# A change to a kernel

A Trainium2 kernel in Tile. Each change is traced through the code before it is run; then its result is given, and at the end why.

## The inputs

From the reference program:

~~~python
kernel_name = 'mk_adj_preln_d2_adj_512_122af1'
def setup_inputs(seed: int = 0):
    np.random.seed(seed)
    _w = jnp.asarray
    def _rec_inputs():
        import jax
        import jax.numpy as jnp
        _gk = jax.random.key(seed)
        x = -0.0002928 + 1 * jax.random.normal(jax.random.fold_in(_gk, 1), (3327, 512), jnp.float32)
        _a = jax.random.bernoulli(jax.random.fold_in(_gk, 2), 0.00480914, (3327, 3327))
        _a = jnp.logical_or(_a, jnp.swapaxes(_a, -1, -2))
        _a = jnp.logical_or(_a, jnp.eye(3327, dtype=bool))
        _af = _a.astype(jnp.float32)
        _af = _af * jax.random.uniform(jax.random.fold_in(_gk, 3), (3327, 3327), jnp.float32, 0.05, 5.41998)
        adj = _af
        return x, adj
    x, adj = _rec_inputs()
    def _L0_gnn_setup():
        import jax, jax.numpy as jnp
        import numpy as np
        N = 8192
        D = 512
        key = jax.random.key(seed)
        ks = jax.random.split(key, 6)
        s = 1.0 / np.sqrt(D)
        return {'x': jax.random.normal(ks[0], (N, D), jnp.float32), 'spatial_encoding': jax.random.normal(ks[1], (N, N), jnp.float32), 'edge_encoding': jax.random.normal(ks[2], (N, N), jnp.float32), 'Wq': jax.random.normal(ks[3], (D, D), jnp.float32) * s, 'bq': jnp.zeros((D,), jnp.float32), 'Wk': jax.random.normal(ks[4], (D, D), jnp.float32) * s, 'bk': jnp.zeros((D,), jnp.float32), 'Wv': jax.random.normal(ks[5], (D, D), jnp.float32) * s, 'bv': jnp.zeros((D,), jnp.float32)}
    _L0_gnn_all = _L0_gnn_setup()
    _L0_gnn_in = {k: v for k, v in _L0_gnn_all.items() if k in ('Wq', 'bq', 'Wk', 'bk', 'Wv', 'bv', )}
    del _L0_gnn_all
    def _L1_gnn_setup():
        import jax, jax.numpy as jnp
        import numpy as np
        N = 4096
        D_IN = 512
        D_OUT = 512
        key = jax.random.key(seed)
        k1, k2, k3 = jax.random.split(key, 3)
        X = jax.random.normal(k1, (N, D_IN), dtype=jnp.float32)
        A = jax.random.uniform(k2, (N, N), dtype=jnp.float32)
        W = jax.random.normal(k3, (D_OUT, D_IN), dtype=jnp.float32) * (1.0 / np.sqrt(D_IN))
        return {'X': X, 'A': A, 'W': W}
    _L1_gnn_all = _L1_gnn_setup()
    _L1_gnn_in = {k: v for k, v in _L1_gnn_all.items() if k in ('W', )}
    del _L1_gnn_all
    return {
        "x": x,
        "adj": adj,
        "L0_gnn_Wq": _L0_gnn_in["Wq"],
        "L0_gnn_bq": _L0_gnn_in["bq"],
        "L0_gnn_Wk": _L0_gnn_in["Wk"],
        "L0_gnn_bk": _L0_gnn_in["bk"],
        "L0_gnn_Wv": _L0_gnn_in["Wv"],
        "L0_gnn_bv": _L0_gnn_in["bv"],
        "L1_gnn_W": _L1_gnn_in["W"],
    }
~~~

## The kernel

This version passes the check below. Parts that the changes do not touch are left out, as marked.

~~~python
import itertools
import math
from contextlib import ExitStack, contextmanager
import concourse.bass as bass
import concourse.tile as tile
from concourse import mybir
from concourse.masks import make_identity
from concourse._compat import with_exitstack
F32 = mybir.dt.float32
AF = mybir.ActivationFunctionType
ALU = mybir.AluOpType
AX = mybir.AxisListType
P = 128
BW = 512
EPS = 1e-5
LOWEST = -3.4028234e38
SMALL, LARGE, RATIO = 1e-20, 1e20, 1024.0
ORDER = ("p5", "p1", "p6", "p7", "p2", "p3", "p4")
B_OF = {"p1": "B11", "p2": "B21", "p3": "B22", "p4": "T4", "p5": "T1", "p6": "T2", "p7": "T3"}
A_OF = {"p1": "A11", "p2": "A12", "p3": "S4", "p4": "A22", "p5": "S1", "p6": "S2", "p7": "S3"}
SUMS = ("S3", "S1", "S2", "S4")
HALF = 13
PAIRS = 6
STRIPS = (0, 14)
HT = (7, 6)
H = tuple(n * P for n in HT)
Q = tuple(n * P // 2 for n in HT)
@with_exitstack
def graph_layers_kernel(
    ctx: ExitStack,
    tc: tile.TileContext,
# ... lines 32 to 39 left out
    out: bass.AP,
    bad: bass.AP,
):
    nc = tc.nc
    N = out.shape[0]
    NP, D = x.shape
    DC = D // P
    NT = NP // P
    scale = 1.0 / math.sqrt(D)
    E = D // 2
    def pieces(n):
        m = n - n % 16
        return [(0, m), (m, n)] if m and m < n else [(0, n)]
    def store(dst, src, n):
        for a, z in pieces(n):
            nc.gpsimd.dma_start(dst[a:z], src[a:z])
    arena = ctx.enter_context(tc.tile_pool(name="arena", bufs=1))
    banks = ctx.enter_context(tc.tile_pool(name="banks", bufs=1, space=bass.MemoryType.PSUM))
    def large(k, shape, name):
        return arena.tile(shape, F32, name=name, tag=f"large{k}")
    def mid(k, shape, name):
        return arena.tile(shape, F32, name=name, tag=f"mid{k}")
    def half(k, shape, name):
        return arena.tile(shape, F32, name=name, tag=f"half{k}")
    def bank(k, name):
        return banks.tile([P, BW], F32, name=name, tag=f"bank{k}")
    def ring(*slots):
        turn = itertools.cycle(slots)
        def take(shape, name):
            kind, k = next(turn)
            return kind(k, shape, name)
        return take
    @contextmanager
    def in_order(*engines):
        traced = nc.cur_bb.bb.instructions
        before = traced[-1]
        yield
        begin = next(k for k in reversed(range(len(traced))) if traced[k] is before) + 1
        last = {}
        for ins in traced[begin:]:
            if ins.engine in engines:
                if ins.engine in last:
                    tc.add_manual_dep(ins, last[ins.engine].name,
                                      mybir.DependencyInfo(mybir.DependencyClass.NoSync, mybir.DependencyReason.DATA),
                                      reason="in_order")
                last[ins.engine] = ins
    const = ctx.enter_context(tc.tile_pool(name="const", bufs=1))
    dram = ctx.enter_context(tc.tile_pool(name="dram", bufs=1, space=bass.MemoryType.DRAM))
    small = ctx.enter_context(tc.tile_pool(name="small", bufs=4))
    ident = const.tile([P, P], F32, name="ident")
    make_identity(nc, ident)
    mhalf = const.tile([P, 1], F32, name="mhalf")
    nc.vector.memset(mhalf, -0.5)
    ones = const.tile([P, 1], F32, name="ones")
    nc.vector.memset(ones, 1.0)
    pad = const.tile([P, 1], F32, name="pad")
# ... lines 96 to 99 left out
    padding = const.tile([P, 1], F32, name="padding")
    nc.vector.tensor_scalar(padding, pad, -1e-3, None, op0=ALU.mult)
    bq_sb = const.tile([P, DC], F32, name="bq_sb")
    nc.sync.dma_start(bq_sb, bq)
    tot = const.tile([P, NT], F32, name="tot")
    E_AT = {"A12": 0, "A22": 1, "A11": 2, "S1": 3, "S3": 4, "S2": 5, "S4": 6}
    qd = dram.tile([P, DC, NP], F32, name="qd")
    pd = [[dram.tile([P, len(E_AT), H[s]], F32, name=f"p{s}_{t}") for t in range(HALF)] for s in range(2)]
    sumd = [[dram.tile([P, len(SUMS), H[s]], F32, name=f"sum{s}_{t}") for t in range(HALF)] for s in range(2)]
    totd = dram.tile([1, NP], F32, name="totd")
    x1d = [dram.tile([P, D], F32, name=f"x1d{i}") for i in range(NT)]
    rowd = [[dram.tile([P, D], F32, name=f"row{g}_{i}") for i in range(NT)] for g in range(3)]
    t2d = [[dram.tile([P, 4, P], F32, name=f"t2{g}_{t}") for t in range(PAIRS + 1)] for g in range(3)]
    def four_sums(o, g):
        nc.vector.tensor_add(o[:, 0:2], g[:, 0:4:3], g[:, 1:2].to_broadcast([P, 2, g.shape[-1]]))
        nc.vector.tensor_add(o[:, 2], o[:, 1], g[:, 0])
        nc.vector.tensor_add(o[:, 3], o[:, 2], g[:, 2])
    def four_differences(b):
        yield nc.vector.tensor_sub(b[4], b[0], b[1])
        yield nc.vector.tensor_add(b[5], b[3], b[4])
        yield nc.vector.tensor_sub(b[6], b[1], b[3])
        yield nc.vector.tensor_sub(b[7], b[2], b[5])
    def diagonal(a, r0, c0):
        lo, hi = max(r0, c0), min(r0 + P, c0 + a.shape[-1])
        return (slice(lo - c0, hi - c0), ident[:, lo - r0 : hi - r0]) if lo < hi else None
    def norm(src):
        st = small.tile([P, 6], F32, name="st")
        nc.vector.bn_stats(st, src)
        mv = small.tile([P, 2], F32, name="mv")
        nc.vector.bn_aggr(mv, st)
        ve = small.tile([P, 1], F32, name="ve")
        nc.vector.tensor_scalar(ve, mv[:, 1:2], EPS, None, op0=ALU.add)
        rstd = small.tile([P, 1], F32, name="rstd")
        nc.gpsimd.tensor_tensor(rstd, ve, mhalf, op=ALU.pow)
        def bias():
            nb = small.tile([P, 1], F32, name="nb")
            nc.vector.scalar_tensor_tensor(nb, mv[:, 0:1], -1.0, rstd, op0=ALU.mult, op1=ALU.mult)
            return nb
        return rstd, bias
    PACKS = ((0, 4), (4, 3), (7, 3), (10, 3))
    TURN = (1, 2, 0, 3)
    A = {"m1": 0, "p2": 1, "p4": 2, "p5": 3, "p6": 4, "p7": 5, "p3": 6}
    B = {"m1": 0, "p2": 2, "p3": 3, "p5": 4, "p6": 5, "p7": 6, "p4": 7}
    hp = [large(k, [P, 7, 2, n * P], f"hp{k}") for k, (_, n) in enumerate(PACKS)]
    def h_of(t, product, c):
        k = next(k for k, (a, n) in enumerate(PACKS) if a <= t < a + n)
        o = (t - PACKS[k][0]) * P
        return hp[k][:, A[product], c, o : o + P]
    def psum_ring(*ks):
        turn = itertools.cycle(ks)
        return lambda name: bank(next(turn), name)
    x_bank, y_bank, z_bank, tp_bank = psum_ring(0, 1), psum_ring(2, 3), psum_ring(4, 5), psum_ring(6, 7)
    class Chain:
        before = None
        def __init__(self, product, first, more, last):
            X, Y, Z = x_bank("X"), y_bank("Y"), z_bank("Z")
# ... lines 156 to 167 left out
            more(3, Y)
            def rest():
                product(Y, "p4", False)
                first(2, Y, 1)
                last()
            Chain.before = rest
        @staticmethod
        def finish():
            if Chain.before:
                Chain.before()
            Chain.before = None
    x_ring = ring(*((mid, k) for k in range(10, 15)), (half, 13), (half, 14))
    n_ring = ring(*((mid, k) for k in range(4)))
    def load_x(i, queue=nc.sync):
        xt = x_ring([P, D], "xt")
        queue.dma_start(xt, x[i * P : (i + 1) * P])
        return xt
    order = [(k, t + y * HALF) for k in TURN for t in range(PACKS[k][0], sum(PACKS[k])) for y in range(2)]
    first = {i: load_x(i, nc.scalar) for _, i in order[:6]}
    def blocks(slots, name):
        return [b[:, k] for b in (half(j, [P, 2, 2, E], name) for j in slots) for k in range(2)]
    w_q, w_k = ([half(k, [P, 2, D], name) for k in slots] for name, slots in (("wq", (0, 1)), ("wk", (2, 3))))
    for c in range(DC):
        for w, src in ((w_q, wq), (w_k, wk)):
            nc.sync.dma_start(w[c // 2][:, c % 2], src[c * P : (c + 1) * P])
    M = blocks(range(4, 8), "M")
    u = const.tile([P, DC], F32, name="u")
    ps = [bank(k, "mm") for k in range(DC)]
# ... lines 196 to 231 left out
    def project_q(k):
# ... lines 233 to 235 left out
        def chain(o):
            def product(ps, name, start):
                for c in range(2):
                    nc.tensor.matmul(ps[:, :w], M[B[name]][:, c, o * P : (o + 1) * P], hp[k][:, A[name], c],
                                     start=start and c == 0, stop=c == 1, skip_group_check=True)
            def first(j, ps, sign):
                d = 2 * (j % 2) + o
                nc.scalar.activation(qs[j][:, o, :w], ps[:, :w], AF.Identity, bias=u[:, d : d + 1], scale=float(sign))
            def more(j, ps):
                nc.vector.tensor_add(qs[j][:, o, :w], qs[j][:, o, :w], ps[:, :w])
            def last():
                if o == 1:
                    for j in range(4):
                        y, z = divmod(j, 2)
                        i = (y * HALF + a) * P
                        nc.gpsimd.dma_start(qd[:, 2 * z : 2 * z + 2, i : i + w], qs[j][:, :, :w])
# ... lines 252 to 265 left out
    def queries(n):
        s, q = groups[n]
        wd = Q[s]
        qt = [half(k, [P, 2, Q[0]], "qt")[:, :, :wd] for k in q_slots[n % 2][:4]]
        for k in range(2):
            for y in range(2):
                c = STRIPS[s] * P + y * H[s] + q * wd
                nc.sync.dma_start(qt[2 * k + y], qd[:, 2 * k : 2 * k + 2, c : c + wd])
        return qt
    def more_queries(n, qt):
        wd = Q[groups[n][0]]
        qt += [half(k, [P, 2, Q[0]], "qt")[:, :, :wd] for k in q_slots[n % 2][4:]]
        for _ in four_differences(qt):
            yield
        nc.scalar.mul(qt[0], qt[0], -1.0)
        yield
    def adjacency(s, q, t):
        wd, c = Q[s], q * Q[s]
        g = [take([P, 2, Q[0]], f"g{k}")[:, :, :wd] for k, take in enumerate(g_rings)]
        for k in range(2):
            r0, c0 = (k * HALF + t) * P, STRIPS[s] * P
            src = adjT[r0 : r0 + P, c0 : c0 + 2 * H[s]].rearrange("p (y w) -> p y w", y=2)
            nc.sync.dma_start(g[k], src[:, :, c : c + wd])
        return g
    class Pair:
        def __init__(self, n, t):
            self.n, self.t = n, t
            self.s, self.q = groups[n]
            self.wd, self.c = Q[self.s], self.q * Q[self.s]
            self.g = adjacency(self.s, self.q, t)
        def to(self, dst):
            return dst[self.s][self.t][:, :, self.c : self.c + self.wd]
        def sum_of_adjacency(self, m):
# ... lines 299 to 310 left out
        def multiply(self, qt):
            wd, g = self.wd, self.g
            a = [g[0][:, 0], g[0][:, 1], g[1][:, 0], g[1][:, 1]]
            def product(ps, name, start):
                for k in range(2):
                    nc.tensor.matmul(ps[:, :wd], h_of(self.t, name, k), qt[B[name]][:, k], start=start and k == 0,
                                     stop=k == 1, skip_group_check=True)
            def first(n, ps, sign):
                nc.vector.scalar_tensor_tensor(a[n], a[n], 2.0, ps[:, :wd], op0=ALU.mult,
                                               op1=ALU.add if sign > 0 else ALU.subtract)
                if n == 2:
                    nc.scalar.activation(g[1], g[1], AF.Exp, **({"bias": pad} if self.t == HALF - 1 else {}))
                    nc.gpsimd.dma_start(self.to(pd)[:, 0:2], g[1])
                beside[{0: 0, 3: 1, 1: 3, 2: 4}[n]]()
            def more(n, ps):
                nc.vector.tensor_add(a[n], a[n], ps[:, :wd])
                if n == 1:
                    nc.scalar.activation(g[0], g[0], AF.Exp)
                beside[{0: 2, 1: 5, 3: 6}[n]]()
            Chain(product, first, more, lambda: None)
        def s3(self):
            self.e = e_ring([P, 2, Q[0]], "e")[:, :, : self.wd]
            nc.vector.tensor_add(self.e[:, 0], self.g[0][:, 0], self.g[0][:, 1])
        def s1(self):
            s1 = self.g[0][:, 1]
            nc.vector.tensor_add(s1, s1, self.g[1][:, 1])
            nc.gpsimd.dma_start(self.to(pd)[:, 2:4], self.g[0])
        def s2(self):
            nc.vector.tensor_add(self.e[:, 1], self.g[0][:, 0], self.g[0][:, 1])
            nc.gpsimd.dma_start(self.to(pd)[:, 4:6], self.e)
        def s4(self):
            self.last = fours[:, self.t % 2, : self.wd]
            nc.vector.tensor_add(self.last, self.e[:, 1], self.g[1][:, 0])
            nc.gpsimd.dma_start(self.to(pd)[:, 6], self.last)
        def gather(self, m):
            if self.t == 0 and m == 0:
                Pair.acc = acc_ring([P, 2, Q[0]], "acc")[:, :, : self.wd]
            acc, new = Pair.acc, self.last if m else self.g[0][:, 1]
            if self.t == 0:
                nc.scalar.copy(acc[:, m], new)
            else:
                nc.vector.tensor_add(acc[:, m], acc[:, m], new)
        def total(self, m, own=None):
            if self.t < HALF - 1:
                return
            acc, ps = Pair.acc, own or tp_bank("tot")
            nc.tensor.matmul(ps[:1, : self.wd], ones, acc[:, m], start=True, stop=True)
            row = acc[:1, m]
            if m == 0:
                nc.vector.tensor_copy(row, ps[:1, : self.wd])
            else:
                nc.vector.tensor_sub(row, ps[:1, : self.wd], acc[:1, 0])
            c0 = (STRIPS[self.s] + (1 - m) * HT[self.s]) * P + self.c
            nc.gpsimd.dma_start(totd[:, c0 : c0 + self.wd], row)
    pairs = {}
    fours = mid(12, [P, 2, Q[0]], "s4")
    steps = [(n, t) for n in range(len(groups)) for t in range(HALF)]
    def fetch(k):
        if k < len(steps):
            pairs[k] = Pair(*steps[k])
    def beside_of(k):
        def on(j, what, *args):
            if 0 <= j < len(steps):
                getattr(pairs[j], what)(*args)
        def difference():
            if k < len(steps) and steps[k][1] >= 6:
                next(more_of, None)
# ... lines 378 to 411 left out
    def totals():
        for m in range(2):
            pairs[len(steps_of_scores) - 1].total(m, bank(ROLE["p8"], "tot"))
        nc.sync.dma_start(tot, totd[0].rearrange("(i p) -> p i", p=P))
    steps_of_scores = steps
    ROLE = {"p1": 0, "p6": 2, "p7": 4, "p5": 6, "p2": 7, "p3": 1, "p4": 5, "p8": 3}
    def seven():
        return {r: bank(ROLE[r], r) for r in ("p1", "p6", "p7", "p5", "p2", "p3", "p4")}
    verdict = []
    def judge():
        if N < NP:
            other = small.tile([P, 1], F32, name="other")
            nc.vector.tensor_sub(other, tot[:, NT - 2 : NT - 1], tot[:, NT - 1 :])
            nc.vector.scalar_tensor_tensor(tot[:, NT - 1 :], other, padding, tot[:, NT - 1 :], op0=ALU.mult, op1=ALU.add)
        within = small.tile([P, NT], F32, name="within")
        nc.vector.tensor_scalar(within, tot, SMALL, None, op0=ALU.is_ge)
        good = small.tile([P, NT], F32, name="good")
        nc.vector.scalar_tensor_tensor(good, tot, LARGE, within, op0=ALU.is_le, op1=ALU.mult)
        most = small.tile([P, 2], F32, name="most")
        nc.vector.tensor_reduce(most[:, 0:1], tot, axis=AX.X, op=ALU.max)
        nc.vector.tensor_reduce(most[:, 1:2], tot, axis=AX.X, op=ALU.min)
        ps = bank(ROLE["p8"], "p8")
# ... lines 434 to 437 left out
    def judged():
        ps, one = verdict[0], small.tile([1, 4], F32, name="one")
        nc.vector.reduce_sum(one[:, 0:1], ps[:1, :NT], axis=AX.X)
        nc.vector.tensor_reduce(one[:, 1:2], ps[:1, P : 2 * P], axis=AX.X, op=ALU.max)
        nc.vector.tensor_reduce(one[:, 2:3], ps[:1, 2 * P : 3 * P], axis=AX.X, op=ALU.min)
        nc.vector.scalar_tensor_tensor(one[:, 3:4], one[:, 2:3], RATIO, one[:, 1:2], op0=ALU.mult, op1=ALU.is_ge)
        nc.vector.scalar_tensor_tensor(one[:, 3:4], one[:, 0:1], NT * P - 0.5, one[:, 3:4], op0=ALU.is_ge, op1=ALU.mult)
        nc.vector.tensor_scalar(bad, one[:, 3:4], 0.5, None, op0=ALU.is_lt)
    sd = const.tile([P, NT], F32, name="sd")
    rs = const.tile([P, NT], F32, name="rs")
    def weights(src):
        w = [half(k, [P, 2, D], "w") for k in (12, 13)]
        for c in range(DC):
            nc.sync.dma_start(w[c // 2][:, c % 2], src[c * P : (c + 1) * P])
        return [w[c // 2][:, c % 2] for c in range(DC)]
    mh = const.tile([P, NT], F32, name="mh")
    nc.vector.memset(mh, -0.5)
    dg = const.tile([P, NT], F32, name="dg")
    bvs = []
    def prepare():
        wv_w1.append(weights(wvT))
        bvs.append(half(11, [P, D], "bv_sb"))
        nc.sync.dma_start(bvs[0], bass.AP(tensor=bv.tensor, offset=bv.offset, ap=[[0, P], [1, D]]))
        LD = adjT.shape[1]
        with nc.allow_non_contiguous_dma(reason="the diagonal, once"):
            nc.sync.dma_start(dg, bass.AP(tensor=adjT.tensor, offset=adjT.offset, ap=[[LD + 1, P], [P * (LD + 1), NT]]))
    def prepared():
        nc.vector.reciprocal(rs, tot)
        nc.vector.tensor_scalar(dg, dg, 1.0, None, op0=ALU.add)
        nc.gpsimd.tensor_tensor(sd, dg, mh, op=ALU.pow)
    wv_w1 = []
    def other_weights():
        wv_w1.append(weights(w1T))
    parts = {}
    def view(k, j):
        if k not in parts:
            n = PACKS[k][1]
            parts[k] = large(k, [P, n, 4, Q[0]], f"part{k}")
        return parts[k][:, j]
    def turns(*views):
        turn = itertools.cycle(views)
        return lambda: view(*next(turn))
    a_ring = turns((0, 0), (0, 1), (0, 2), (0, 3), (1, 0))
    o_ring3 = turns((1, 1), (1, 2), (2, 0))
    b_ring = ring(*((half, k) for k in (0, 1, 2, 3, 8, 9, 10)))
    r_ring = ring(*((half, k) for k in (4, 5, 6, 7)))
    cts = {}
    def set_up():
        free = [view(k, j)[:, 2 * m : 2 * m + 2] for k, j in ((2, 2), (3, 0), (3, 1), (3, 2)) for m in range(2)]
        free = [f.rearrange("p a w -> p (a w)") for f in free] + [mid(k, [P, H[0]], f"ct{k}") for k in range(10)]
        for s in range(2):
            cts[s] = [[free.pop()[:, : H[s]] for d in range(DC)] for y in range(2)]
        cts["to"] = [free.pop() for k in range(2)]
    spare = [(mid, k) for k in range(10, 15)]
    job_ring = ring(*spare[2:], (half, 14))
    h_ring = ring(*spare[:2])
    ts_ring = ring(*spare[:3])
    xr_ring = ring(*spare[:3], (half, 14))
    out_ring = ring((half, 12), (half, 13), *spare[3:])
    xr_last = ring(*((half, k) for k in (4, 5, 6, 7)), (mid, 10), (mid, 11))
    out_last = ring((half, 12), (half, 13), *spare[2:], (half, 14))
    def left(g, s, what, t):
        js = [HALF - 1] if t is None else [t, t + PAIRS]
        a = a_ring().rearrange("p a w -> p (a w)")[:, : len(js) * H[s]].rearrange("p (k w) -> p k w", k=len(js))
        for k, j in enumerate(js):
            if g == 0:
                nc.sync.dma_start(a[:, k], pd[s][j][:, E_AT[what], :])
                continue
            if what in SUMS:
                nc.sync.dma_start(a[:, k], sumd[s][j][:, SUMS.index(what), :])
                continue
            y, z = int(what[1]) - 1, int(what[2]) - 1
            r0, c0 = (z * HALF + j) * P, STRIPS[s] * P + y * H[s]
            nc.sync.dma_start(a[:, k], adjT[r0 : r0 + P, c0 : c0 + H[s]])
            d = diagonal(a[:, k], r0, c0)
            if d:
                nc.vector.tensor_add(a[:, k, d[0]], a[:, k, d[0]], d[1])
        return a.rearrange("p k (y w) -> p k y w", y=2)
    class Right:
        def __init__(self, g, r, t):
            self.g, self.r = g, r
            self.its = (HALF - 1,) if t is None else (t, t + PAIRS)
            self.n = len(self.its)
            self.t2 = t2d[g][PAIRS if t is None else t]
        def rows(self, dst, h, z):
            for k, i in enumerate(self.its):
                src = rowd[self.g][h * HALF + i]
                nc.sync.dma_start(dst[:, k], src if z is None else src[:, z * E : (z + 1) * E])
# ... lines 526 to 553 left out
    class Step:
        def __init__(self, g, r, s, t, right):
            self.g, self.r, self.s, self.t, self.right = g, r, s, t, right
        def load(self):
            self.a = left(self.g, self.s, A_OF[self.r], self.t)
        def sums(self):
            if self.t is None:
                return
            self.o = o_ring3()[:, :, : Q[self.s]]
            four_sums(self.o, self.a.rearrange("p k y w -> p (k y) w"))
        def multiply(self, ps):
            a, b, w = self.a, self.right.b, Q[self.s]
            if self.t is None:
                for k, (y, z) in enumerate(((0, 0), (0, 1), (1, 0), (1, 1))):
                    nc.tensor.matmul(ps[("p2", "p3", "p4", "p8")[k]][:, :w], b[:, z], a[:, 0, y],
                                     start=k == 3, stop=True)
                return
            o = self.o
            for r, i, m in (
                ("p1", 0, a[:, 0, 0]), ("p6", 5, o[:, 2]), ("p7", 6, o[:, 0]), ("p5", 4, o[:, 1]),
                ("p2", 2, a[:, 1, 0]), ("p3", 3, o[:, 3]), ("p4", 7, a[:, 1, 1]),
            ):
                nc.tensor.matmul(ps[r][:, :w], b[:, i], m, start=self.t == 0,
                                 stop=self.t == PAIRS - 1 and r in ("p1", "p5", "p6", "p7"))
    def gather(ct, r, s, ps):
        hw, qw = H[s], Q[s]
        def region(y, z):
            return [ct[y][2 * z + k] for k in range(2)]
        place = {"p5": (1, 1), "p1": (0, 0)}.get(r)
        if place:
            to = region(*place)
        else:
            to = [cts["to"][k][:, :hw] for k in range(2)]
        p = {k: v[:, :qw] for k, v in ps.items()}
        lo, hi = slice(0, qw), slice(qw, hw)
        r11, r12, r21, r22 = region(0, 0), region(0, 1), region(1, 0), region(1, 1)
        def settle(w):
            for k in range(2):
                if r == "p6":
                    nc.vector.tensor_sub(r12[k][:, w], to[k][:, w], r11[k][:, w])
                elif r == "p7":
                    nc.vector.tensor_add(r21[k][:, w], to[k][:, w], r12[k][:, w])
                    nc.vector.tensor_sub(r12[k][:, w], r22[k][:, w], r12[k][:, w])
                    nc.vector.tensor_sub(r22[k][:, w], r21[k][:, w], r22[k][:, w])
                elif not place:
                    into = {"p2": r11, "p3": r12, "p4": r21}[r]
                    nc.vector.tensor_add(into[k][:, w], into[k][:, w], to[k][:, w])
        c11, c12, c21, c22 = to[0][:, lo], to[1][:, lo], to[0][:, hi], to[1][:, hi]
        nc.scalar.copy(c11, p["p1"])
        nc.vector.tensor_sub(c22, p["p6"], c11)
        nc.vector.tensor_add(c21, c22, p["p7"])
        nc.vector.tensor_sub(c12, c22, p["p5"])
        nc.vector.tensor_sub(c22, c21, p["p5"])
        nc.vector.tensor_add(c11, c11, p["p2"])
        nc.vector.tensor_sub(c12, p["p3"], c12)
        if r == "p4" and s == 1:
            settle(lo)
        nc.vector.tensor_add(c21, c21, p["p4"])
        nc.vector.tensor_add(c22, c22, p["p8"])
        return lambda: settle(hi if r == "p4" and s == 1 else slice(0, hw))
    def where(i):
        s = int(i >= STRIPS[1])
        return (s, *divmod(i - STRIPS[s], HT[s]))
    class Job:
        def __init__(self, k, s, j):
            self.k, self.s, self.j = k, s, j
        def load(self):
            s, j, w = self.s, self.j, H[self.s]
            self.a, self.b = (job_ring([P, H[0]], "job")[:, :w] for _ in range(2))
            r0, c0 = (self.k * HALF + j) * P, STRIPS[s] * P
            nc.sync.dma_start(self.a, sumd[s][j][:, 1 + self.k])
            nc.sync.dma_start(self.b, adjT[r0 : r0 + P, c0 : c0 + w])
            self.d = diagonal(self.b, r0, c0)
        def make(self):
            nc.vector.tensor_add(self.a, self.a, self.b)
            if self.d:
                nc.vector.tensor_add(self.a[:, self.d[0]], self.a[:, self.d[0]], self.d[1])
            nc.gpsimd.dma_start(sumd[self.s][self.j][:, 2 + self.k], self.a)
    def times_weights(i, w):
        s, y, k = where(i)
        ps = bank(ROLE["p8"], "p8")
        for d in range(DC):
            nc.tensor.matmul(ps, cts[s][y][d][:, k * P : (k + 1) * P], w[d], start=d == 0, stop=d == DC - 1)
        return ps
    xts = {}
    def attend_load(i):
        xts[i] = view(2, 1).rearrange("p a w -> p (a w)")[:, len(xts) % 3 * D :][:, :D]
        nc.scalar.dma_start(xts[i], x[i * P : (i + 1) * P])
    def attend(i):
        xt, ps = xts[i], times_weights(i, wv_w1[0])
        nc.vector.scalar_tensor_tensor(xt, ps, rs[:, i : i + 1], xt, op0=ALU.mult, op1=ALU.add)
        nc.vector.tensor_add(xt, xt, bvs[0])
        nc.gpsimd.dma_start(x1d[i], xt)
        normed[i] = norm(xt)
    def attended(i):
        h1 = h_ring([P, D], "h1")
        nc.scalar.activation(h1, xts[i], AF.Relu, bias=normed[i][1](), scale=normed[i][0])
        nc.gpsimd.dma_start(rowd[1][i], h1)
    normed = {}
    def temp(i):
        ps = times_weights(i, wv_w1[1])
        ts = ts_ring([P, D], "ts")
        nc.scalar.mul(ts, ps, sd[:, i : i + 1])
        nc.gpsimd.dma_start(rowd[2][i], ts)
    xrs = {}
    def finish_load(i, z=(0, 1), spot=None):
        c0, c1 = z[0] * E, (z[-1] + 1) * E
        xrs[i] = (xr_ring if spot is None else xr_last)([P, D], "xr")
        nc.scalar.dma_start(xrs[i][:, c0:c1], x1d[i][:, c0:c1])
    def finish(i, z=(0, 1), spot=None):
        s, y, k = where(i)
        n = min(P, N - i * P)
        c0, c1 = z[0] * E, (z[-1] + 1) * E
        xr = xrs[i]
        pt = bank(ROLE["p8"] if spot is None else spot, "pt")
        for d in range(c0 // P, c1 // P):
            nc.tensor.transpose(pt[:, d * P : (d + 1) * P], cts[s][y][d][:, k * P : (k + 1) * P], ident)
        o = (out_ring if spot is None else out_last)([P, D], "r")
        nc.scalar.activation(o[:, c0:c1], pt[:, c0:c1], AF.Relu, scale=sd[:, i : i + 1])
        nc.vector.tensor_add(o[:, c0:c1], o[:, c0:c1], xr[:, c0:c1])
        store(out[i * P : i * P + n, c0:c1], o[:n, c0:c1], n)
    every = (*range(PAIRS), None)
    rights = {(g, r, t): Right(g, r, t) for g in range(3) for r in ORDER for t in every}
    steps = [Step(g, r, s, t, rights[g, r, t]) for g in range(3) for r in ORDER for s in range(2) for t in every]
    between = {}
    def number_of(g, r, s, t):
        return ((g * len(ORDER) + r) * 2 + s) * len(every) + t
    def at(k, what, *args):
        between.setdefault(k, []).append((what, args))
    early = []
    for g in range(3):
        for n, r in enumerate(ORDER):
            for t, e in enumerate(every):
                k = number_of(g, n, 0, t)
                rh = rights[g, r, e]
                lead, make = (3, 2) if g and n == 0 else (5, 3)
                for what, when in ((rh.load, k - lead), (rh.make, k - make)):
                    if when < 0:
                        early.append(what)
                    else:
                        at(when, what)
    jobs = [Job(k, s, j) for k in range(2) for s in range(2) for j in range(HALF)]
# ... lines 696 to 700 left out
    def rows(g, k, i, *z):
        if g == 0:
            at(k - 1, attend_load, i)
            at(k, attend, i)
            at(k + 1, attended, i)
        elif g == 1:
            at(k, temp, i)
        else:
            at(k - 1, finish_load, i, *z)
            at(k, finish, i, *z)
    for g in range(3):
        for t, i in {2: 0, 3: 1, 4: 2, 5: 3}.items():
            rows(g, number_of(g, 5, 1, t), i)
        for t, i in enumerate((4, 5, 6, 14, 15, 16)):
            rows(g, number_of(g, 6, 0, t), i)
        for t, its in {1: (7,), 2: (8, 9), 3: (10,), 4: (11, 12), 5: (13,)}.items():
            for i in its:
                rows(g, number_of(g, 6, 1, t), i)
        if g < 2:
            for k, i in enumerate((*range(20, 26), *range(17, 20))):
                rows(g, number_of(g + 1, 0, 0, 0) + 2 * k, i)
    for t, i in enumerate((17, 18, 19)):
        rows(2, number_of(2, 6, 1, t), i)
    for t, i in enumerate(range(20, NT)):
        rows(2, number_of(2, 4, 0, t), i, (1,))
    for k, what in ((1, totals), (2, prepare), (6, prepared), (8, judge), (9, judged)):
        at(k, what)
    at(number_of(1, 1, 0, 4), other_weights)
    for k in range(3):
        steps[k].load()
    for what in early:
        what()
    for k in range(2):
        steps[k].sums()
    banks_of = {}
    def run(k):
        step = steps[k]
        if k + 3 < len(steps):
            steps[k + 3].load()
        if step.t == 0:
            banks_of.update(seven())
        if not cts:
            set_up()
        if step.t is None:
            banks_of["p8"] = bank(ROLE["p8"], "p8")
        step.multiply(banks_of)
        rest = gather(cts[step.s], step.r, step.s, banks_of) if step.t is None else None
        if k + 2 < len(steps):
            steps[k + 2].sums()
        if rest:
            rest()
        for what, args in between.get(k, ()):
            what(*args)
    last = number_of(2, 6, 1, 0)
    with in_order(*(e.engine for e in (nc.vector, nc.tensor, nc.gpsimd, nc.scalar, nc.sync))):
        for k in range(last):
            run(k)
    for k in range(last, len(steps)):
        run(k)
    for i in range(20, NT):
        finish_load(i, (0,), True)
    for n, i in enumerate(range(20, NT)):
        finish(i, (0,), (0, 2, 4, 6, 7, 1)[n])
@with_exitstack
def general_kernel(
    ctx: ExitStack,
# ... lines 767 to 777 left out
):
    nc = tc.nc
    N, D = x.shape
    DC = D // P
    NT = (N + P - 1) // P
    NB = (N + BW - 1) // BW
    TB = BW // P
    scale = 1.0 / math.sqrt(D)
    def rows(i):
        return min(P, N - i * P)
    def width(b):
        return min(BW, N - b * BW)
    def tiles_of(b):
        return range(b * TB, min(NT, (b + 1) * TB))
    def pieces(n):
        m = n - n % 16
        return [(0, m), (m, n)] if m and m < n else [(0, n)]
    def load(dst, src, n):
        for a, z in pieces(n):
            nc.sync.dma_start(dst[a:z], src[a:z])
    def store(dst, src, n):
        for a, z in pieces(n):
            nc.gpsimd.dma_start(dst[a:z], src[a:z])
    const = ctx.enter_context(tc.tile_pool(name="const", bufs=1))
    held = ctx.enter_context(tc.tile_pool(name="held", bufs=1))
    work = ctx.enter_context(tc.tile_pool(name="work", bufs=2))
    psum = ctx.enter_context(tc.tile_pool(name="psum", bufs=2, space=bass.MemoryType.PSUM))
    dram = ctx.enter_context(tc.tile_pool(name="dram", bufs=1, space=bass.MemoryType.DRAM))
    ident = const.tile([P, P], F32, name="ident")
    make_identity(nc, ident)
    mhalf = const.tile([P, 1], F32, name="mhalf")
    nc.vector.memset(mhalf, -0.5)
    bq_sb = const.tile([P, DC], F32, name="bq_sb")
    nc.sync.dma_start(bq_sb, bq)
    qh = [held.tile([P, DC, TB * P if b < NB - 1 else len(tiles_of(b)) * P], F32, name=f"qh{b}")
          for b in range(NB)]
    def h1(i):
        b, t = divmod(i, TB)
        return qh[b][: rows(i), :, t * P : (t + 1) * P]
    x1d = [dram.tile([rows(i), D], F32, name=f"x1d{i}") for i in range(NT)]
    def layernorm(dst, src, n):
        st = work.tile([P, 6], F32, name="st")
        nc.vector.bn_stats(st[:n], src)
        mv = work.tile([P, 2], F32, name="mv")
        nc.vector.bn_aggr(mv[:n], st[:n])
        ve = work.tile([P, 1], F32, name="ve")
        nc.vector.tensor_scalar(ve[:n], mv[:n, 1:2], EPS, None, op0=ALU.add)
        rstd = work.tile([P, 1], F32, name="rstd")
        nc.gpsimd.tensor_tensor(rstd[:n], ve[:n], mhalf[:n], op=ALU.pow)
        nc.vector.tensor_scalar(dst, src, mv[:n, 0:1], rstd[:n], op0=ALU.subtract, op1=ALU.mult)
    with tc.tile_pool(name="kv", bufs=1) as kv:
        hT = [kv.tile([P, DC, width(b)], F32, name=f"hT{b}") for b in range(NB)]
        v = [kv.tile([P, D], F32, name=f"v{i}") for i in range(NT)]
        with tc.tile_pool(name="proj", bufs=1) as proj:
            def load_x(i):
                xt = proj.tile([P, D], F32, name="xt", bufs=4)
                load(xt, x[i * P : i * P + rows(i)], rows(i))
                return xt
            first = [load_x(i) for i in tiles_of(0)]
            w = {}
            def weight(nm, src, tag):
                w[nm] = proj.tile([P, DC, D], F32, name=f"w{nm}", tag=tag)
                nc.sync.dma_start(w[nm], src.rearrange("(c p) o -> p c o", p=P))
            weight("q", wq, "wqv")
            weight("k", wk, "wk")
            bv_sb = proj.tile([P, D], F32, name="bv_sb")
            nc.sync.dma_start(bv_sb, bass.AP(tensor=bv.tensor, offset=bv.offset, ap=[[0, P], [1, D]]))
            M = proj.tile([P, DC, D], F32, name="M")
            u = proj.tile([P, DC], F32, name="u")
            def merged():
                for r in range(DC):
                    ps = psum.tile([P, D], F32, name="mm", bufs=4)
# ... lines 850 to 853 left out
                for r in range(DC):
                    ps = psum.tile([P, D], F32, name="mm", bufs=4)
# ... lines 856 to 859 left out
            def h_transposed(b):
                for i in tiles_of(b):
                    n, t = rows(i), i % TB
                    xt = first[i] if b == 0 else load_x(i)
                    layernorm(xt[:n], xt[:n], n)
                    pt = psum.tile([P, DC, P], F32, name="tp")
                    for c in range(DC):
                        nc.tensor.transpose(pt[:, c, :n], xt[:n, c * P : (c + 1) * P], ident[:n, :n])
                    nc.scalar.activation(hT[b][:, :, t * P : t * P + n], pt[:, :, :n], AF.Relu)
            def project(b):
                wd = width(b)
                for o in range(DC):
                    ps = psum.tile([P, BW], F32, name="mm", bufs=4)
# ... lines 873 to 877 left out
                for i in tiles_of(b):
                    n, t = rows(i), i % TB
                    ps = psum.tile([P, D], F32, name="av")
# ... lines 881 to 892 left out
        sp = att.enter_context(tc.tile_pool(name="sp", bufs=2 * NB))
        S = {}
        def scores(i):
            n = rows(i)
            qb, t = divmod(i, TB)
            mx = work.tile([P, NB], F32, name="mx")
            ch = []
            for c in range(NB):
                wd = width(c)
                s = sp.tile([P, BW], F32, name="s")
                load(s[:n, :wd], adj[i * P : i * P + n, c * BW : c * BW + wd], n)
                ch.append(s)
            xt = work.tile([P, D], F32, name="xr")
            load(xt[:n], x[i * P : i * P + n], n)
            for c in range(NB):
                wd = width(c)
                ps = psum.tile([P, BW], F32, name="mm", bufs=4)
# ... lines 910 to 914 left out
            nmx = work.tile([P, 1], F32, name="nmx")
            nc.vector.tensor_reduce(nmx[:n], mx[:n], axis=AX.X, op=ALU.max, negate=True)
            sums = work.tile([P, NB], F32, name="sums")
# ... lines 918 to 921 left out
            tot = work.tile([P, 1], F32, name="tot")
            nc.vector.reduce_sum(tot[:n], sums[:n], axis=AX.X)
            rs = work.tile([P, 1], F32, name="rs")
            nc.vector.reciprocal(rs[:n], tot[:n])
            S[i] = ch, xt, rs
        def transposed(i, c):
            n = rows(i)
            pt = psum.tile([P, TB, P], F32, name="tp")
            sb = work.tile([P, TB, P], F32, name="pT", bufs=3)
# ... lines 931 to 940 left out
        def attend(i):
            n = rows(i)
            _, xt, rs = S[i]
            ps = psum.tile([P, D], F32, name="av")
# ... lines 945 to 954 left out
            y = work.tile([P, D], F32, name="y", bufs=1)
# ... lines 956 to 964 left out
    with tc.tile_pool(name="conv", bufs=1) as conv:
        w1 = conv.tile([P, DC, D], F32, name="w1")
        nc.sync.dma_start(w1, w1T.rearrange("(c p) o -> p c o", p=P))
        ts = [conv.tile([P, D], F32, name=f"ts{i}") for i in range(NT)]
        dg = [conv.tile([P, 1], F32, name=f"dg{i}") for i in range(NT)]
        sd = [conv.tile([P, 1], F32, name=f"sd{i}") for i in range(NT)]
        def chunk(j, b, diagonal):
            m, wd = rows(j), width(b)
            a = conv.tile([P, BW], F32, name="a", bufs=12)
            load(a[:m, :wd], adjT[j * P : j * P + m, b * BW : b * BW + wd], m)
            if j // TB == b:
# ... lines 976 to 978 left out
                if diagonal:
                    junk = conv.tile([P, P], F32, name="junk", bufs=2)
# ... lines 981 to 984 left out
        def temp(b, axt):
            for i in tiles_of(b):
                n, t = rows(i), i % TB
                ps = psum.tile([P, D], F32, name="av")
                for d in range(DC):
                    nc.tensor.matmul(ps[:n], axt[:, d, t * P : t * P + n], w1[:, d, :],
                                     start=d == 0, stop=d == DC - 1)
                nc.vector.tensor_scalar(ts[i][:n], ps[:n], sd[i][:n], None, op0=ALU.mult)
        waiting = None
        for b in range(NB):
            wd = width(b)
            acc = [psum.tile([P, BW], F32, name="mm", bufs=4) for _ in range(DC)]
            for j in range(NT):
                m = rows(j)
                a = chunk(j, b, True)
                for d in range(DC):
                    nc.tensor.matmul(acc[d][:, :wd], h1(j)[:, d, :], a[:m, :wd],
                                     start=j == 0, stop=j == NT - 1)
                if j == 1 and waiting:
                    temp(*waiting)
            axt = conv.tile([P, DC, BW], F32, name="axt", bufs=2)
# ... lines 1006 to 1009 left out
        for b in range(NB):
            its = tiles_of(b)
            acc = [psum.tile([P, D], F32, name="mm", bufs=4) for _ in its]
            res = []
            for i in its:
                xr = conv.tile([P, D], F32, name="x1", bufs=8)
                load(xr, x1d[i], rows(i))
                res.append(xr)
            for j in range(NT):
                m = rows(j)
                a = chunk(j, b, False)
                for t, i in enumerate(its):
                    n = rows(i)
                    nc.tensor.matmul(acc[t][:n], a[:m, t * P : t * P + n], ts[j][:m],
                                     start=j == 0, stop=j == NT - 1)
                if j == 1 and waiting:
                    temp(*waiting)
                    waiting = None
            for t, i in enumerate(its):
                n = rows(i)
                r = conv.tile([P, D], F32, name="r", bufs=4)
# ... lines 1031 to 1033 left out
def kernel(x, adj, L0_gnn_Wq, L0_gnn_bq, L0_gnn_Wk, L0_gnn_bk, L0_gnn_Wv, L0_gnn_bv, L1_gnn_W):
# ... lines 1035 to 1037 left out
    def plain(a):
        return np.ascontiguousarray(np.asarray(a))
    def padded(a):
        a = np.asarray(a)
        n = -(-a.shape[0] // P) * P
        t = np.zeros((n, a.shape[1] if a.shape[1] % P == 0 else n), a.dtype)
        t[: a.shape[0], : a.shape[1]] = a
        return t
    def turned(a):
        return np.ascontiguousarray(np.asarray(a).T)
    def columns(a):
        return np.ascontiguousarray(np.asarray(a).reshape(-1, P).T)
# ... lines 1050 to 1062 left out
    for name, a in ins.items():
        arrays[f"in_{name}_dram"] = a
        args.append(nc.dram_tensor(f"in_{name}_dram", a.shape, mybir.dt.from_np(a.dtype), kind="ExternalInput").ap())
    out = nc.dram_tensor("out_dram", x.shape, F32, kind="ExternalOutput").ap()
    with tile.TileContext(nc) as tc:
        with tc.tile_pool(name="flag", bufs=1) as flag:
            bad = flag.tile([1, 1], mybir.dt.int32, name="bad")
            x_in, adj_in, *rest = args
            graph_layers_kernel(tc, x_in, *rest, out, bad)
            with tc.If(nc.values_load(bad, min_val=0, max_val=1) > 0):
                general_kernel(tc, x_in[: x.shape[0]], adj_in, *rest, out)
    r = run_bass_kernel_spmd(nc, [arrays], core_ids=[0])
    return r.results[0]["out_dram"]
~~~

## The check

Each version is built for the chip and then run in the instruction-level simulator with its race detector on. The run must end, and the outputs must be finite and agree with the reference within bounds. A version can fail by a data race, a semaphore race, a deadlock, NaN or inf, wrong values, a read of memory that it has not written, or a refusal by the build. The simulator fills memory that was never written with NaN and refuses most reads of bytes that still belong to an earlier tile. Tile gives a tile its slot at its first write; tiles of one tag take their slots in the order in which the code first writes them, while other ready work may be reordered; a deadlock over slots is found when the kernel is built.

## Change 1, to the kernel above

~~~diff
--- before.py
+++ after.py
@@ -50,9 +50,9 @@
     def pieces(n):
         m = n - n % 16
         return [(0, m), (m, n)] if m and m < n else [(0, n)]
-    def store(dst, src, n):
+    def store(dst, src, n, queue=nc.gpsimd):
         for a, z in pieces(n):
-            nc.gpsimd.dma_start(dst[a:z], src[a:z])
+            queue.dma_start(dst[a:z], src[a:z])
     arena = ctx.enter_context(tc.tile_pool(name="arena", bufs=1))
     banks = ctx.enter_context(tc.tile_pool(name="banks", bufs=1, space=bass.MemoryType.PSUM))
     def large(k, shape, name):
@@ -575,7 +575,8 @@
             ):
                 nc.tensor.matmul(ps[r][:, :w], b[:, i], m, start=self.t == 0,
                                  stop=self.t == PAIRS - 1 and r in ("p1", "p5", "p6", "p7"))
-    def gather(ct, r, s, ps):
+    flags = []
+    def gather(ct, r, s, ps, last):
         hw, qw = H[s], Q[s]
         def region(y, z):
             return [ct[y][2 * z + k] for k in range(2)]
@@ -587,30 +588,39 @@
         p = {k: v[:, :qw] for k, v in ps.items()}
         lo, hi = slice(0, qw), slice(qw, hw)
         r11, r12, r21, r22 = region(0, 0), region(0, 1), region(1, 0), region(1, 1)
-        def settle(w):
-            for k in range(2):
-                if r == "p6":
-                    nc.vector.tensor_sub(r12[k][:, w], to[k][:, w], r11[k][:, w])
-                elif r == "p7":
-                    nc.vector.tensor_add(r21[k][:, w], to[k][:, w], r12[k][:, w])
-                    nc.vector.tensor_sub(r12[k][:, w], r22[k][:, w], r12[k][:, w])
-                    nc.vector.tensor_sub(r22[k][:, w], r21[k][:, w], r22[k][:, w])
-                elif not place:
-                    into = {"p2": r11, "p3": r12, "p4": r21}[r]
-                    nc.vector.tensor_add(into[k][:, w], into[k][:, w], to[k][:, w])
+        into = r21 if last else None
         c11, c12, c21, c22 = to[0][:, lo], to[1][:, lo], to[0][:, hi], to[1][:, hi]
         nc.scalar.copy(c11, p["p1"])
         nc.vector.tensor_sub(c22, p["p6"], c11)
         nc.vector.tensor_add(c21, c22, p["p7"])
         nc.vector.tensor_sub(c12, c22, p["p5"])
         nc.vector.tensor_sub(c22, c21, p["p5"])
-        nc.vector.tensor_add(c11, c11, p["p2"])
-        nc.vector.tensor_sub(c12, p["p3"], c12)
-        if r == "p4" and s == 1:
-            settle(lo)
-        nc.vector.tensor_add(c21, c21, p["p4"])
-        nc.vector.tensor_add(c22, c22, p["p8"])
-        return lambda: settle(hi if r == "p4" and s == 1 else slice(0, hw))
+        if into is None:
+            nc.vector.tensor_add(c11, c11, p["p2"])
+            nc.vector.tensor_sub(c12, p["p3"], c12)
+            nc.vector.tensor_add(c21, c21, p["p4"])
+            nc.vector.tensor_add(c22, c22, p["p8"])
+        else:
+            o11, o12, o21, o22 = (t[k][:, w] for t, k, w in ((into, 0, lo), (into, 1, lo), (into, 0, hi), (into, 1, hi)))
+            nc.vector.tensor_add(o11, o11, c11)
+            nc.vector.tensor_sub(o12, o12, c12)
+            nc.vector.tensor_add(o21, o21, c21)
+            nc.vector.tensor_add(o22, o22, c22)
+            flags.append(nc.values_load(bad, min_val=0, max_val=1))
+            for o, k in ((o11, "p2"), (o12, "p3"), (o21, "p4"), (o22, "p8")):
+                nc.vector.tensor_add(o, o, p[k])
+        def settle():
+            for k in range(2):
+                if r == "p6":
+                    nc.vector.tensor_sub(r12[k], to[k], r11[k])
+                elif r == "p7":
+                    nc.vector.tensor_add(r21[k], to[k], r12[k])
+                    nc.vector.tensor_sub(r12[k], r22[k], r12[k])
+                    nc.vector.tensor_sub(r22[k], r21[k], r22[k])
+                elif not place and into is None:
+                    t = {"p2": r11, "p3": r12, "p4": r21}[r]
+                    nc.vector.tensor_add(t[k], t[k], to[k])
+        return settle
     def where(i):
         s = int(i >= STRIPS[1])
         return (s, *divmod(i - STRIPS[s], HT[s]))
@@ -660,7 +670,7 @@
         c0, c1 = z[0] * E, (z[-1] + 1) * E
         xrs[i] = (xr_ring if spot is None else xr_last)([P, D], "xr")
         nc.scalar.dma_start(xrs[i][:, c0:c1], x1d[i][:, c0:c1])
-    def finish(i, z=(0, 1), spot=None):
+    def finish(i, z=(0, 1), spot=None, queue=nc.gpsimd):
         s, y, k = where(i)
         n = min(P, N - i * P)
         c0, c1 = z[0] * E, (z[-1] + 1) * E
@@ -671,7 +681,7 @@
         o = (out_ring if spot is None else out_last)([P, D], "r")
         nc.scalar.activation(o[:, c0:c1], pt[:, c0:c1], AF.Relu, scale=sd[:, i : i + 1])
         nc.vector.tensor_add(o[:, c0:c1], o[:, c0:c1], xr[:, c0:c1])
-        store(out[i * P : i * P + n, c0:c1], o[:n, c0:c1], n)
+        store(out[i * P : i * P + n, c0:c1], o[:n, c0:c1], n, queue)
     every = (*range(PAIRS), None)
     rights = {(g, r, t): Right(g, r, t) for g in range(3) for r in ORDER for t in every}
     steps = [Step(g, r, s, t, rights[g, r, t]) for g in range(3) for r in ORDER for s in range(2) for t in every]
@@ -721,6 +731,8 @@
                 rows(g, number_of(g + 1, 0, 0, 0) + 2 * k, i)
     for t, i in enumerate((17, 18, 19)):
         rows(2, number_of(2, 6, 1, t), i)
+    for n, i in enumerate(range(20, NT)):
+        at(number_of(2, 6, 1, 2) + n // 2, finish_load, i, (0,), True)
     for t, i in enumerate(range(20, NT)):
         rows(2, number_of(2, 4, 0, t), i, (1,))
     for k, what in ((1, totals), (2, prepare), (6, prepared), (8, judge), (9, judged)):
@@ -744,23 +756,19 @@
         if step.t is None:
             banks_of["p8"] = bank(ROLE["p8"], "p8")
         step.multiply(banks_of)
-        rest = gather(cts[step.s], step.r, step.s, banks_of) if step.t is None else None
+        rest = gather(cts[step.s], step.r, step.s, banks_of, k == len(steps) - 1) if step.t is None else None
         if k + 2 < len(steps):
             steps[k + 2].sums()
         if rest:
             rest()
         for what, args in between.get(k, ()):
             what(*args)
-    last = number_of(2, 6, 1, 0)
     with in_order(*(e.engine for e in (nc.vector, nc.tensor, nc.gpsimd, nc.scalar, nc.sync))):
-        for k in range(last):
+        for k in range(len(steps)):
             run(k)
-    for k in range(last, len(steps)):
-        run(k)
-    for i in range(20, NT):
-        finish_load(i, (0,), True)
-    for n, i in enumerate(range(20, NT)):
-        finish(i, (0,), (0, 2, 4, 6, 7, 1)[n])
+        for n, i in enumerate(range(20, NT)):
+            finish(i, (0,), (0, 2, 4, 6, 7, 1)[n], (nc.sync, nc.gpsimd)[n % 2])
+    return flags[0]
 @with_exitstack
 def general_kernel(
     ctx: ExitStack,
@@ -1068,8 +1076,7 @@
         with tc.tile_pool(name="flag", bufs=1) as flag:
             bad = flag.tile([1, 1], mybir.dt.int32, name="bad")
             x_in, adj_in, *rest = args
-            graph_layers_kernel(tc, x_in, *rest, out, bad)
-            with tc.If(nc.values_load(bad, min_val=0, max_val=1) > 0):
+            with tc.If(graph_layers_kernel(tc, x_in, *rest, out, bad) > 0):
                 general_kernel(tc, x_in[: x.shape[0]], adj_in, *rest, out)
     r = run_bass_kernel_spmd(nc, [arrays], core_ids=[0])
     return r.results[0]["out_dram"]
~~~

### Trace

**Step 1. The hunks, in the diff's order.**
- `store` takes `queue=nc.gpsimd`; it touches only the DRAM stores to `out`.
- `gather` takes `last`. A list `flags` appears, `settle` loses its column argument, and the final combination accumulates into `r21` directly. It touches `cts`, `cts["to"]`, banks p2, p3, p4 and p8, and `bad`.
- `finish` takes `queue`.
- `at(number_of(2, 6, 1, 2) + n // 2, finish_load, i, (0,), True)` moves six loads into the step loop. They use `xr_last`, that is half 4 to 7, mid10 and mid11, on the scalar queue.
- `run` passes `k == len(steps) - 1`.
- `in_order` now spans all steps and the last `finish` calls; the trailing loads are gone, and `flags[0]` is returned.
- `tc.If` takes the returned value instead of a load made after the call.

**Step 2. Arithmetic of the new `gather`.** On the last step r is "p4", s is 1 and `into = r21`. H[1] is 768 and Q[1] is 384, so `lo` is 0:384 and `hi` is 384:768. Previously `to[0]` ended as [c11+p2 | c21+p4], `to[1]` as [p3−c12 | c22+p8], and r21 gained both. Now `o11 += c11`, `o12 -= c12`, `o21 += c21`, `o22 += c22`, followed by `o += p[k]` with p2, p3, p4, p8. The column o12 gains p3−c12, as before. `r21` is a list of two views, so `t[k][:, w]` is a legal slice. Each `tensor_add(o, o, p[k])` has one PSUM input, and the Trainium skill's PSUM page allows VectorE at most one tensor input from PSUM. The sum closes as equal.

**Step 3. `settle` on other steps.** For p2, p3 and p4 with s=0, `into is None` and the full-width add remains. Full tiles in `cts[s]` are already `[:, : H[s]]` wide, and `to` is sliced to `:hw`. For the last step nothing is emitted after the direct adds. In the comprehension `t`, `k` and `w` are local to it. Names close.

**Step 4. `bad` and `flags`.** `judged` writes `bad` at step 9, in group 0. `values_load` is traced in the final `gather`, at step 3·7·2·7−1 = 293. The write precedes the read by far, and `flags[0]` is filled exactly once because `last` is true once. The instructions inside `values_load` are not printed; nothing printed makes this a fault.

**Step 5. Which loads move, and where.** NT is 26, so `range(20, NT)` gives n=0..5. Write k0..k6 for `number_of(2, 6, 1, 0..6)`. Loads 20 and 21 go to k2, 22 and 23 to k3, 24 and 25 to k4. The ring `xr_last` gives half4, half5, half6, half7, mid10, mid11 in that order, so tile 24 takes mid10 and tile 25 takes mid11.

**Step 6. Are half4 to half7 free at k2?** These also serve `r_ring`. The last `Right` load is at `number_of(2,6,0,6) - 5` and its make at −3, both before k0. The bodies of `load` and `make` are left out, so only this timing can be stated. No conflict appears from printed lines.

**Step 7. Are mid10 and mid11 free at k4?** They are shared with `xr_ring = ring(*spare[:3], (half, 14))`, which cycles mid10, mid11, mid12, half14. Counting its calls in program order:
- For `number_of(2,4,0,t)`, six calls (20..25), indices 0..5.
- For `number_of(2,5,1,t)`, four calls (0..3), indices 6..9.
- For `number_of(2,6,0,t)`, six calls (4, 5, 6, 14, 15, 16), indices 10..15.
- At (2,6,0,6), tile 17, index 16, mid10.
- At k0, tile 7 index 17 on mid11 and tile 18 index 18 on mid12.
- At k1, tile 8 index 19 on half14, tile 9 index 20 on mid10, tile 19 index 21 on mid11.
- At k2, tile 10 index 22 on mid12.
- At k3, tile 11 index 23 on half14 and tile 12 index 24 on mid10.
- At k4, tile 13 index 25 on mid11.

The order within `between[k4]` follows the `at` calls: finish 11, finish 12, load 13, then the new load 24 and load 25.

**Step 8. Tile 24 on mid10.** Its predecessor is tile 12. `finish(12)` is traced at k4 before load 24, so all accessors of tile 12 precede it. This closes.

**Step 9. Tile 25 on mid11.** Its predecessor is tile 13, loaded just before at k4. Tile 13's reader is `finish(13)`, put at k5 by `5: (13,)`. So load 25 needs a slot that is released only after `nc.vector.tensor_add(o[:, c0:c1], o[:, c0:c1], xr[:, c0:c1])` of k5. Can that instruction run before load 25? It reads `o`, which `nc.scalar.activation(o[:, c0:c1], pt[:, c0:c1], AF.Relu, ...)` of k5 writes. Both load 25 (`nc.scalar.dma_start`) and that activation are on the scalar engine.

**Step 10. What orders those two.** `in_order` gives every instruction on a listed engine a dependency on the previous one of that engine, with `nc.scalar` among them. Its range was `range(last)`, with last = k0, so k4 and k5 were outside it; the loads of 20..25 also came after every step. Now `for k in range(len(steps))` lies inside. The activation of `finish(13)` therefore follows load 25.

The cycle is: load 25 waits for mid11 from tile 13; tile 13's release waits for the add; the add waits for the activation; the activation waits for load 25. With `bufs=1` and tag `mid11` no other slot exists.

**Step 11. Remaining places.** The final `finish` calls name banks 0, 2, 4, 6, 7 and 1, and alternate stores between sync and gpsimd. Tile tracks those dependencies, and both engines may issue a plain DMA. `xrs[i]` for 20..25 is overwritten only after the earlier `finish(i, (1,))` at group (2,4), so no wrong tile is picked up. These places give no earlier fault.

**Step 12. Weighing.** The direct accumulation into r21 is sound. The decisive fault is the pair on mid11: tile 13 is loaded at k4 and read at k5, and tile 25 is put in its slot between the two, under an order that forbids running the later activation first. It rests on fixed ring counts and on every schedule meeting it, so the forecast is that the build's scheduler stops on a slot deadlock.

Verdict before the run: it deadlocks (chance of passing: 4 in 100).

### Result

The version deadlocked.

~~~text
DeadlockException: Deadlock detected!
Tile xr_10343 (needed by I-10344, InstDMACopy from kernel.py::672) is waiting for a slot of tag 'mid11' of pool 'arena' (bufs=1); all of that tag's slots are held by xr_10339.
Tile p8_10361 (needed by I-10365, InstMatmult from kernel.py::568) is waiting for a slot of tag 'bank3' of pool 'banks' (bufs=1); all of that tag's slots are held by pt_10352.
If the tiles on a line above must be live at the same time, raise bufs= for their tag or give some of them another tag.
  line 1075, in kernel: with tile.TileContext(nc) as tc:
~~~

## Trying a fix

Steps 9 and 10 found it: `xr_10343` is likely the load of tile 25 on `mid11`, the holder `xr_10339` tile 13, and `pt_10352` on `bank3` its unfinished `finish(13)`. One repair is to trace load 25 after that call at k5, under the same order.

~~~diff
--- before.py
+++ after.py
@@ -733,5 +733,5 @@
         rows(2, number_of(2, 6, 1, t), i)
     for n, i in enumerate(range(20, NT)):
-        at(number_of(2, 6, 1, 2) + n // 2, finish_load, i, (0,), True)
+        at(number_of(2, 6, 1, 2) + (n + 1) // 2, finish_load, i, (0,), True)
     for t, i in enumerate(range(20, NT)):
         rows(2, number_of(2, 4, 0, t), i, (1,))
~~~

The loads now fall at k2, k3, k3, k4, k4 and k5. Load 25 is registered after `finish(13)` at k5, so the last reader of `mid11` precedes it; load 24 still follows `finish(12)` on `mid10`, and `bank3` is freed before k6. No slot or byte is added. What remains open is `values_load` inside the ordered range, whose instructions are not printed, and the left-out users of half 4 to 7. Both look sound, so a pass is likely. Chance of passing: 84 in 100.

The patched version passed the check.

The run confirms that tracing load 25 after `finish(13)` removes the cycle, and the check met no second fault; the version was not run on a chip. Of the loads, only load 25 was named as waiting in the message. The move of loads 21 and 23 comes from the formula and is no part of the cure. The patch cures the fault, for the check, by placement alone. It gives up one step of lead for loads 21, 23 and 25, and all six stay inside the step loop. The moved `values_load` and the direct adds passed only as part of the whole.

## Why change 1 failed

The deciding rule is that a tag's one slot is held until its tile's last accessor, so that accessor must not depend on the load that waits for the slot. The single slot comes from the code's `bufs=1`, and the wait on its holder is in the message. Before the change the last loads were traced after every step and outside `in_order`, so every reader from `xr_ring` was traced ahead of them.

On a chip. The build stops while the instructions are being ordered, so no program exists and nothing reaches a chip.

The trace in hindsight. The forecast was right. Steps 7, 9 and 10 decided it, and the recount agrees: six, four and six calls, then tile 17 at index 16, tile 24 on `mid10` after `finish(12)`, and the final `gather` at step 293. The `bank3` line of the message is a consequence that the trace did not follow. Steps 4 and 6 leaned on unprinted code: what `values_load` emits, and the bodies of `Right`'s `load` and `make`. The patched version keeps the moved `values_load` and the loads on half 4 to 7, and it passed.

To carry over. When loads are moved earlier into a region whose engines are pinned to program order, count every ring that shares their tags and check that no accessor of each slot's previous tile depends on the new load. Through data or the order pinned on an engine, an accessor traced before the load does not. One traced later closes a cycle if it depends on the load, directly or through the order pinned on an engine.
